# A change to a kernel

A Trainium2 kernel in Tile for eight cores. Each change is traced through the code before it is run; then its result is given, and at the end why.

## The inputs

From the reference program:

~~~python
kernel_name = 'mk_recurrent_d1_jaxref_r8_442af5'
~~~

The reference program's inputs, by name, type and shape, before any split over the cores:

~~~text
L0_attn_x: bfloat16 [2, 1024, 512]
L0_attn_Wq: bfloat16 [512, 512]
L0_attn_Wkv: bfloat16 [512, 256]
L0_attn_Wo: bfloat16 [512, 512]
L0_attn_bo: bfloat16 [512]
L0_ffn_gate_w: bfloat16 [1376, 512]
L0_ffn_up_w: bfloat16 [1376, 512]
L0_ffn_down_w: bfloat16 [512, 1376]
L0_ffn_gate_a: bfloat16 [16, 512]
L0_ffn_gate_b: bfloat16 [1376, 16]
L0_ffn_up_a: bfloat16 [16, 512]
L0_ffn_up_b: bfloat16 [1376, 16]
L0_ffn_down_a: bfloat16 [16, 1376]
L0_ffn_down_b: bfloat16 [512, 16]
~~~

## The kernel

This version passes the check below.

~~~python
from contextlib import ExitStack
import concourse.bass as bass
import concourse.tile as tile
from concourse import mybir
BF = mybir.dt.bfloat16
F16 = mybir.dt.float16
F32 = mybir.dt.float32
ALU = mybir.AluOpType
ACTF = mybir.ActivationFunctionType
AX = mybir.AxisListType
PSUM = bass.MemoryType.PSUM
D = 512
HID = 1376
SH = HID // 8
RANK = 16
NT = 11
SBW = 2 * 4 * SH + NT * 64
SHIFT = 152.0
EPS = 1e-5
FFN_SLOTS = (2, 3, 4) + tuple(range(6, 18))
GROUPS = [list(range(8))]
def input_shard_spec():
    return {}
def hw(t):
    return 128 if t < 10 else HID - 1280
def kernel(tc: tile.TileContext, ins: dict, outs: list) -> None:
    nc = tc.nc
    ins = {k: v[:] for k, v in ins.items()}
    x = ins["L0_attn_x"]
    out = outs[0][:]
    pid = nc.partition_id()
    c = pid % 4
    b = pid // 4
    with (
        tc.tile_pool(name="const", bufs=1) as cp,
        tc.tile_pool(name="work", bufs=2) as wp,
        tc.tile_pool(name="pp", bufs=8) as pp,
        tc.tile_pool(name="ps_s", bufs=3, space=PSUM) as ps_s,
        tc.tile_pool(name="ps_a", bufs=1, space=PSUM) as ps_a,
        tc.tile_pool(name="ps_m", bufs=1, space=PSUM) as ps_m,
        tc.manual_schedule(),
    ):
        ve, ac, gp, pe = nc.vector, nc.scalar, nc.gpsimd, nc.tensor
        xown = cp.tile([128, 2, 512], BF, name="xown")
        xv = x.rearrange("b (t i f) d -> b f i t d", t=2, i=128, f=4)
        nc.sync.dma_start(out=xown[:, 0, :], in_=xv[bass.ds(b, 1), bass.ds(c, 1), :, 0, :])
        ac.dma_start(out=xown[:, 1, :], in_=xv[bass.ds(b, 1), bass.ds(c, 1), :, 1, :])
        wkv = cp.tile([128, 4, 256], BF, name="wkv")
        nc.sync.dma_start(out=wkv[:], in_=ins["L0_attn_Wkv"].rearrange("(k p) n -> p k n", p=128))
        wq = cp.tile([128, 4, 512], BF, name="wq")
        gub = cp.tile([86, 2, 2, 16], BF, name="gub")
        gua = cp.tile([112, 2, 2, 512], BF, name="gua")
        dwa = cp.tile([80, HID], BF, name="dwa")
        db = cp.tile([64, 16], BF, name="db")
        ones_f = cp.tile([128, 128], F32, name="ones_f")
        zz = cp.tile([128, 512], BF, name="zz")
        ve.memset(ones_f[:], 1.0)
        ve.memset(zz[:], 0.0)
        ident_f = cp.tile([128, 128], F32, name="ident_f")
        rowi = cp.tile([128, 1], F32, name="rowi")
        gp.affine_select(
            out=ident_f[:], in_=ones_f[:], pattern=[[-1, 128]], compare_op=ALU.is_equal,
            fill=0.0, base=0, channel_multiplier=1,
        )
        for g in range(4):
            gp.iota(
                rowi[32 * g : 32 * g + 32, :], pattern=[[0, 1]], base=0, channel_multiplier=1,
                allow_small_or_imprecise_dtypes=True,
            )
        gp.memset(gua[64:96, :, :, :], 0.0)
        wo = cp.tile([128, 4, 512], BF, name="wo")
        bo = cp.tile([1, 512], BF, name="bo")
        def fsl(n):
            return ins[n][bass.ds(pid * SH, SH), :].rearrange("(f p) d -> p f d", p=86)
        nc.sync.dma_start(out=wq[:], in_=ins["L0_attn_Wq"].rearrange("(k p) n -> p k n", p=128))
        for a, n in enumerate(("gate", "up")):
            nc.sync.dma_start(out=gub[:, a, :, :], in_=fsl(f"L0_ffn_{n}_b"))
        for a, n in enumerate(("gate", "up")):
            nc.sync.dma_start(out=gua[0:86, a, :, :], in_=fsl(f"L0_ffn_{n}_w"))
            nc.sync.dma_start(out=gua[96:112, a, :, :], in_=ins[f"L0_ffn_{n}_a"].unsqueeze(1).to_broadcast([16, 2, 512]))
        nc.sync.dma_start(out=db[:], in_=ins["L0_ffn_down_b"][bass.ds(pid * 64, 64), :])
        for f in range(2):
            for r0, r1, src in (
                (0, 64, ins["L0_ffn_down_w"][bass.ds(pid * 64, 64), :]),
                (64, 80, ins["L0_ffn_down_a"]),
            ):
                nc.sync.dma_start(
                    out=dwa[r0:r1, f * 688 : f * 688 + 688].rearrange("p (r s) -> p r s", r=8),
                    in_=src.rearrange("p (r f s) -> f p r s", r=8, f=2)[f],
                )
        id16 = cp.tile([128, 128], F16, name="id16")
        idb = cp.tile([128, 128], BF, name="idb")
        rgu = cp.tile([112, 2, 2, 86], BF, name="rgu")
        rdn = cp.tile([80, 64], BF, name="rdn")
        onec = cp.tile([128, 1], BF, name="onec")
        gsend = cp.tile([128, 2], BF, name="gsend")
        onesb = cp.tile([1, 128], BF, name="onesb")
        epst = cp.tile([128, 1], F32, name="epst")
        mrow = cp.tile([128, 4, 32], F32, name="mrow")
        ve.memset(epst[:], EPS)
        for g in range(4):
            gp.iota(
                mrow[32 * g : 32 * g + 32, :, :], pattern=[[1, 4], [4, 32]], base=-g, channel_multiplier=-4,
                allow_small_or_imprecise_dtypes=True,
            )
        ve.memset(rgu[64:96, :, :, :], 0.0)
        wkvv = wkv[:].rearrange("p k (h g a e) -> p k h g a e", h=2, g=4, a=2)
        wk2 = cp.tile([128, 4, 4, 2, 16], BF, name="wk2")
        wv2 = cp.tile([128, 4, 2, 4, 16], BF, name="wv2")
        wq2 = cp.tile([128, 4, 4, 4, 2, 16], BF, name="wq2")
        wqv = wq[:].rearrange("p k (g h r e) -> p k h r g e", g=4, h=2, r=4)
        vaug = cp.tile([128, 2, 8, 4, 32], F16, name="vaug")
        vz = vaug[:].rearrange("p b j g e -> p (b j g) e")
        gp.memset(vz[:, :, 16:32], 0.0)
        gp.memset(vz[:, :, 16:17], 1.0)
        tab = cp.tile([128, 2, 5], F32, name="tab")
        sel = cp.tile([128, 2, 5], F32, name="sel")
        m4 = cp.tile([128, 4, 32], BF, name="m4")
        mask = cp.tile([128, 32], BF, name="mask")
        selv = cp.tile([128, 64], F16, name="selv")
        own, nown, e16, qb, qm = ([sel[:, h, i : i + 1] for h in range(2)] for i in range(5))
        half = (b, 1 - b)
        xnT = cp.tile([128, 4, 256], F16, name="xnT")
        kT = [[cp.tile([128, 4, 128], F16, name=f"kT{h}{q}") for q in range(2)] for h in range(2)]
        qT = [[cp.tile([128, 4, 128], F16, name=f"qT{h}{t}") for t in range(2)] for h in range(2)]
        stats = cp.tile([128, 2, 6], F32, name="stats")
        mv = cp.tile([128, 2, 2], F32, name="mv")
        sd = cp.tile([128, 2], F32, name="sd")
        rs = cp.tile([128, 2], F32, name="rs")
        kb = cp.tile([128, 2], F32, name="kb")
        kvs = cp.tile([128, 2, 2, 4, 32], F16, name="kvs")
        kraw = [cp.tile([128, 4, 8, 32], F16, name=f"kraw{t}") for t in range(2)]
        vraw = [cp.tile([128, 4, 8, 32], F16, name=f"vraw{t}") for t in range(2)]
        def busy(n, pool=ps_m, tag="m"):
            pz = pool.tile([128, 512], F32, name="pz", tag=tag)
            for _ in range(n):
                pe.matmul(pz[:], zz[:, 0:128], zz[:], start=True, stop=True)
        def place_wq():
            for h in range(2):
                for rep in range(4):
                    ve.tensor_copy(wq2[:, :, rep, :, bass.ds(half[h], 1), :].squeeze(3), wqv[:, :, h, rep])
        send = cp.tile([128, SBW], BF, name="send")
        wgu = cp.tile([128, 8, 2, 8, 86], BF, name="wgu")
        wdn = cp.tile([128, 8, NT, 64], BF, name="wdn")
        wguf = wgu[:].rearrange("p a f r s -> p a (f r s)")
        def prep_bt():
            pb = ps_s.tile([128, 4, 86], F32, name="mb", tag="S")
            for a in range(2):
                for f in range(2):
                    pe.matmul(
                        pb[96:112, 2 * a + f, :], gub[:, a, f, :], idb[0:86, 0:86], start=True, stop=True,
                        tile_position=(0, 96),
                    )
            ac.copy(rgu[96:112].rearrange("p a f s -> p (a f) s"), pb[96:112])
        def prep_bd():
            pb = ps_s.tile([128, 64], F32, name="mbd", tag="S")
            pe.matmul(pb[64:80], db[:], idb[0:64, 0:64], start=True, stop=True, tile_position=(0, 64))
            ac.copy(rdn[64:80], pb[64:80])
        def prep_gu(f):
            pw = ps_s.tile([128, 8, 128], F32, name="mw", tag="S")
            for a in range(2):
                for k in range(4):
                    pe.matmul(
                        pw[:, 4 * a + k, 0:86], gua[:, a, f, k * 128 : k * 128 + 128], rgu[:, a, f, :],
                        start=True, stop=True,
                    )
            ac.copy(
                send[:, 4 * SH * f : 4 * SH * (f + 1)].rearrange("p (a s) -> p a s", a=8), pw[:, :, 0:86]
            )
        def prep_dn():
            pd = ps_s.tile([128, 16, 64], F32, name="md", tag="S")
            for t in range(NT):
                m = hw(t)
                pe.matmul(pd[0:m, t, :], dwa[:, 128 * t : 128 * t + m], rdn[:], start=True, stop=True)
            ve.tensor_scalar(
                send[:, 8 * SH : SBW - 64], pd[:, 0:10].rearrange("p t d -> p (t d)"), 0.5, None, op0=ALU.mult
            )
            ve.tensor_scalar(send[0:96, SBW - 64 : SBW], pd[0:96, 10, :], 0.5, None, op0=ALU.mult)
        warm = cp.tile([128, 1], F32, name="warm")
        ve.tensor_copy(id16[:], ident_f[:])
        ve.tensor_copy(idb[:], ident_f[:])
        ve.tensor_copy(selv[:], id16[:, bass.ds(b * 64, 64)])
        ve.tensor_copy(rdn[0:64], idb[0:64, 0:64])
        ve.memset(send[96:128, SBW - 64 : SBW], 0.0)
        ve.tensor_scalar(tab[:, 0, 0:1], rowi[:], 16.0, None, op0=ALU.is_lt)
        ve.tensor_scalar(tab[:, 1, 0:1], rowi[:], 16.0, None, op0=ALU.is_ge)
        ve.tensor_scalar(tab[:, 0, 2:3], rowi[:], 16.0, None, op0=ALU.is_equal)
        ve.tensor_scalar(tab[:, 1, 2:3], rowi[:], 0.0, None, op0=ALU.is_equal)
        ve.tensor_scalar(tab[:, :, 1:2], tab[:, :, 0:1], -0.5, None, op0=ALU.mult)
        ve.tensor_scalar(tab[:, :, 3:4], tab[:, :, 2:3], -SHIFT, None, op0=ALU.mult)
        ve.tensor_scalar(tab[:, :, 4:5], tab[:, :, 2:3], -1.0, 1.0, op0=ALU.mult, op1=ALU.add)
        busy(8)
        def ln(t):
            ve.bn_stats(stats[:, t, :], xown[:, t, :])
            ve.bn_aggr(mv[:, t, :], stats[:, t, :])
            ac.activation(sd[:, t : t + 1], mv[:, t, 1:2], ACTF.Sqrt, bias=epst[:])
            if t == 0:
                for h in range(2):
                    ve.tensor_copy(sel[:, h : h + 1, :], tab[:, bass.ds(half[h], 1), :])
            ve.reciprocal(rs[:, t : t + 1], sd[:, t : t + 1])
            xn = wp.tile([128, 512], F16, name="xn")
            ve.tensor_scalar(
                xn[:], xown[:, t, :], mv[:, t, 0:1], rs[:, t : t + 1], op0=ALU.subtract, op1=ALU.mult
            )
            pt = ps_s.tile([128, 4, 128], F16, name="mt", tag="S")
            for k in range(4):
                pe.transpose(pt[:, k, :], xn[:, k * 128 : k * 128 + 128], id16[:])
            return pt
        def kv_mm(t, a):
            w = (wk2, wv2)[a]
            p_ = ps_s.tile([128, 128], F32, name="mk", tag="S")
            for k in range(4):
                pe.matmul(
                    p_[:], w[:, k].rearrange("p a b e -> p (a b e)"), xnT[:, k, 128 * t : 128 * t + 128],
                    start=k == 0, stop=k == 3,
                )
            (ac.copy if t else ve.tensor_copy)(kvs[:, a, t].rearrange("p j s -> p (j s)"), p_[:])
        pt0 = ln(0)
        pt1 = ln(1)
        ac.activation(warm[:], sd[:, 1:2], ACTF.Exp, scale=-1.0)
        for h in range(2):
            ve.tensor_copy(wk2[:, :, :, bass.ds(half[h], 1), :].squeeze(3), wkvv[:, :, h, :, 0, :])
        ve.tensor_copy(xnT[:, :, 0:128], pt0[:])
        for h in range(2):
            ve.tensor_copy(wv2[:, :, h, :, :], wkvv[:, :, h, :, 1, :])
        kv_mm(0, 0)
        kv_mm(0, 1)
        ve.tensor_copy(rgu[0:86].rearrange("p a f s -> p (a f) s"), idb[0:86, 0:86].unsqueeze(1).to_broadcast([86, 4, 86]))
        place_wq()
        ve.tensor_copy(xnT[:, :, 128:256], pt1[:])
        ve.tensor_scalar(m4[:], mrow[:], 0.0, None, op0=ALU.is_ge)
        ve.tensor_copy(mask[:].unsqueeze(1), m4[:, bass.ds(c, 1), :])
        ve.memset(onesb[:], 1.0)
        ve.memset(onec[:], 1.0)
        ve.memset(gsend[:], 0.0)
        qraw = cp.tile([128, 4, 128], F16, name="qraw")
        pqs = []
        def q_mm(t):
            if t == 0:
                pq = ps_a.tile([128, 4, 128], F32, name="mq0", tag="O")
            else:
                pq = ps_m.tile([128, 4, 128], F32, name="mq", tag="m")
            for rep in range(4):
                for k in range(4):
                    pe.matmul(
                        pq[:, rep, :], wq2[:, k, rep].rearrange("p g z e -> p (g z e)"),
                        xnT[:, k, 128 * t : 128 * t + 128], start=k == 0, stop=k == 3,
                    )
            if t == 0:
                ac.activation(qT[0][t][:], pq[:], ACTF.Identity, bias=qb[0], scale=qm[0])
                pqs.append(pq)
            else:
                ve.tensor_copy(qraw[:], pq[:])
        stack = ExitStack()
        landing = [kraw[0][:], vraw[0][:], wgu[:], kraw[1][:], vraw[1][:], wdn[:]]
        cc = stack.enter_context(tc.collective(replica_groups=GROUPS, shared_outs=landing, sems=7))
        def cast(n, dst, src, pattern):
            inc = cc.remote_dma_broadcast_einops(dst, src, remote_sem=cc.sems[n], repeat=pattern)
            return lambda: cc.wait_inc(cc.sems[n], inc, acquire=[dst])
        def cast_kv(t):
            return [cast(2 * t + a, (kraw, vraw)[a][t][:], kvs[:, a, t], "R p j s -> S p j R s") for a in range(2)]
        def cast_gu(f):
            return cast(
                4 + f, wgu[:, :, f], send[:, 4 * SH * f : 4 * SH * (f + 1)].rearrange("p (a s) -> p a s", a=8),
                "R p a s -> S p a R s",
            )
        def cast_dn():
            return cast(
                6, wdn[:], send[:, 8 * SH :].rearrange("p (t d) -> p t d", d=64), "R p t d -> S p R t d"
            )
        lands = cast_kv(0)
        q_mm(0)
        prep_bt()
        prep_gu(0)
        lands.append(cast_gu(0))
        kv_mm(1, 0)
        kv_mm(1, 1)
        prep_bd()
        prep_gu(1)
        lands += cast_kv(1)
        lands.append(cast_gu(1))
        def k_recv(h, q):
            eng = gp if q or h else ve
            if q == 0:
                ve.tensor_scalar(
                    kb[:, h : h + 1], kraw[0][:, 0, 4 * h, 0:1], nown[h], e16[h], op0=ALU.mult, op1=ALU.add
                )
            eng.tensor_scalar(
                kT[h][q][:].rearrange("p j (c s) -> p j c s", c=4),
                kraw[q][:, :, 4 * h : 4 * h + 4, :], own[h], kb[:, h : h + 1], op0=ALU.mult, op1=ALU.add,
            )
        def v_recv(q):
            pv = ps_m.tile([128, 2, 4, 64], F32, name="mvv", tag="m")
            for h in range(2):
                for jj in range(4):
                    pe.matmul(
                        pv[:, h, jj, :], vraw[q][:, jj, 4 * h : 4 * h + 4, :].rearrange("p c s -> p (c s)"),
                        selv[:], start=True, stop=True,
                    )
            for h in range(2):
                ve.tensor_copy(
                    vaug[:, h, 4 * q : 4 * q + 4, :, 0:16], pv[:, h].rearrange("p j (g e) -> p j g e", g=4)
                )
        def load_rest():
            gp.memset(wo[:, :, 0:1], 0.0)
            gp.memset(bo[:, 0:1], 0.0)
            for gl in range(2):
                for h in range(2):
                    nc.sync.dma_start(
                        out=wo[64 * gl : 64 * gl + 64, 2 * h : 2 * h + 2, :],
                        in_=ins["L0_attn_Wo"].rearrange("(gp gl h p) d -> gl h p gp d", gp=2, gl=2, h=2, p=64)[gl, h],
                    )
            nc.sync.dma_start(out=bo[:], in_=ins["L0_attn_bo"].unsqueeze(0))
        pending, late = [], []
        hid = cp.tile([128, NT + 1, 256], BF, name="hid")
        g2 = cp.tile([128, 2, 512], F32, name="g2")
        good = cp.tile([128, 4, 4, 4], F32, name="good")
        gsum = cp.tile([128, 2], F32, name="gsum")
        gall = cp.tile([128, 8, 2], BF, name="gall")
        goodn = cp.tile([1, 1], mybir.dt.int32, name="goodn")
        ctxT = [cp.tile([128, 4, 128], BF, name=f"ctx{t}") for t in range(2)]
        def ffn_up(tt):
            ts = slice(128 * tt, 128 * tt + 128)
            for u0 in range(0, NT, 2):
                nu = min(2, NT - u0)
                m = hw(u0)
                pg = ps_m.tile([128, 2, 2, 128], F32, name="mg", tag="m")
                for a in (1, 0):
                    for u in range(nu):
                        for k in range(4):
                            o = 128 * (u0 + u)
                            pe.matmul(
                                pg[0:m, a, u, :], wguf[:, 4 * a + k, o : o + m], xnT[:, k, ts],
                                start=k == 0, stop=k == 3,
                            )
                    if a == 1:
                        yield
                sb = wp.tile([128, 2, 2, 128], F32, name="sb")
                ve.tensor_copy(sb[0:m, :, 0:nu], pg[0:m, :, 0:nu])
                def post(u0=u0, nu=nu, m=m, sb=sb):
                    th = wp.tile([128, 2, 128], F32, name="th")
                    ac.activation(th[0:m, 0:nu], sb[0:m, 0, 0:nu], ACTF.Tanh, scale=0.5)
                    gu = wp.tile([128, 2, 128], F32, name="gu")
                    gp.tensor_tensor(gu[0:m, 0:nu], sb[0:m, 0, 0:nu], sb[0:m, 1, 0:nu], op=ALU.mult)
                    late.append(lambda: ve.scalar_tensor_tensor(
                        hid[0:m, u0 : u0 + nu, ts], th[0:m, 0:nu], 1.0, gu[0:m, 0:nu], op0=ALU.add, op1=ALU.mult
                    ))
                pending.append(post)
                yield
        def ffn_down(t):
            pf = ps_m.tile([128, 512], F32, name="mf", tag="m")
            for u in range(NT):
                m = hw(u)
                pe.matmul(
                    pf[:].rearrange("p (r d) -> p r d", r=8),
                    hid[0:m, u, t * 128 : t * 128 + 128],
                    wdn[0:m, :, u, :],
                    start=u == 0, stop=u == NT - 1,
                )
                if u % 2 and u < 10:
                    yield
            sb = wp.tile([128, 512], F32, name="sb2")
            (ac.copy if t else ve.tensor_copy)(sb[:], pf[:])
            def post():
                th = wp.tile([128, 512], F32, name="th2")
                ac.activation(th[:], sb[:], ACTF.Tanh, scale=0.5)
                late.append(lambda: ve.scalar_tensor_tensor(
                    g2[:, t, :], th[:], 1.0, sb[:], op0=ALU.add, op1=ALU.mult
                ))
            pending.append(post)
            yield
        every = [[cp.tile([128, 8, 256], BF, name=f"every{t}{q}") for q in range(2)] for t in range(2)]
        def wo_mm(t, us, first, last):
            if first:
                pos[t] = (ps_s if t else ps_m).tile([128, 512], F32, name="mo", tag="S" if t else "m")
                pe.matmul(pos[t][:], onesb[:], bo[:], start=True, stop=False)
            for u in us:
                pe.matmul(pos[t][:], ctxT[t][:, u, :], wo[:, u, :], start=False, stop=last and u == us[-1])
        pos = {}
        def finish(t, again=False):
            y = wp.tile([128, 512], F32, name="y")
            yo = wp.tile([128, 512], BF, name="yo")
            last = t == 1 and not again
            outs_ = [e[:] for e in every[t]] + ([gall[:]] if last else [])
            with tc.collective(replica_groups=GROUPS, shared_outs=outs_, sems=len(outs_)) as cc:
                incs = []
                if last:
                    ve.tensor_scalar(good[:], good[:], 0.0, None, op0=ALU.is_equal)
                    ve.tensor_reduce(gsum[:, 0:1], good[:].rearrange("p a b c -> p (a b c)"), axis=AX.X, op=ALU.add)
                    ve.tensor_copy(gsend[:, 0:1], gsum[:, 0:1])
                    ginc = cc.remote_dma_broadcast_einops(
                        gall[:], gsend[:], remote_sem=cc.sems[2], repeat="R p f -> S p R f"
                    )
                if not last:
                    ve.scalar_tensor_tensor(y[:], pos[t][:], 0.5, g2[:, t], op0=ALU.mult, op1=ALU.mult)
                for q in range(2):
                    qs = slice(256 * q, 256 * q + 256)
                    if last:
                        ve.scalar_tensor_tensor(y[:, qs], pos[t][:, qs], 0.5, g2[:, t, qs], op0=ALU.mult, op1=ALU.mult)
                    ve.tensor_tensor(yo[:, qs], y[:, qs], xown[:, t, qs], op=ALU.add)
                    incs.append(cc.remote_dma_broadcast_einops(
                        every[t][q][:], yo[:, qs], remote_sem=cc.sems[q], repeat="R p f -> S p R f"
                    ))
                for q in range(2):
                    cc.wait_inc(cc.sems[q], incs[q], acquire=[every[t][q][:]])
                if last:
                    cc.wait_inc(cc.sems[2], ginc, acquire=[gall[:]])
            for q in range(2):
                qs = slice(256 * q, 256 * q + 256)
                for bb in range(2):
                    (nc.sync if bb == 0 or t == 0 else nc.scalar).dma_start(
                        out=out[bb].rearrange("(t i c) d -> t i c d", t=2, i=128, c=4)[t][:, :, qs],
                        in_=every[t][q][:, 4 * bb : 4 * bb + 4, :],
                    )
        def sets_of(t):
            d = 4 * t
            out = []
            for h in range(2):
                out += [[(h, d, 0, 0)], [(h, d + 1, 32, 0), (h, d + 3, 96, 384)]]
                if h == 0:
                    out.append([(0, d + 2, 64, 0), (1, d + 2, 64, 256)])
                out += [[(h, j, 0, 0)] for j in range(d)]
            return out
        sets = [(t, ps) for t in range(2) for ps in sets_of(t)]
        left = {(t, h): 4 + 4 * t for t in range(2) for h in range(2)}
        Os = {}
        def scores(st):
            t, ps = st
            S = [ps_s.tile([128, 2, 512], F32, name="S", tag="S") for _ in range(2)]
            for h, j, i0, c0 in ps:
                n = 128 - i0
                for g in range(4):
                    pe.matmul(
                        S[g // 2][:, g % 2, c0 : c0 + 4 * n].rearrange("p (r n) -> p r n", r=4),
                        kT[h][j // 4][32 * g : 32 * g + 32, j % 4, :],
                        qT[h][t][32 * g : 32 * g + 32, :, i0:128],
                        start=True, stop=True,
                    )
            return S
        def expo(st, S):
            P = pp.tile([128, 2, 512], BF, name="P")
            ac.activation(P[:], S[:], ACTF.Exp, scale=0.25)
            return P
        def masks(st, P, eng2):
            t, ps = st
            for u, (h, j, i0, c0) in enumerate(ps):
                n = 128 - i0
                if j >= 4 * t:
                    dv = P[:, :, c0 : c0 + 4 * n].rearrange("p g (r n) -> p g r n", r=4)[:, :, :, 0:32]
                    (eng2 if u else ve).tensor_tensor(
                        dv, dv, mask[:].unsqueeze(1).unsqueeze(1).to_broadcast([128, 2, 4, 32]), op=ALU.mult
                    )
        def pv(t, part, Ps):
            h, j, i0, c0 = part
            full = 4 + 4 * t
            if left[t, h] == full:
                Os[t, h] = ps_a.tile([128, 4, 128], F32, name="O", tag="O")
            O, n = Os[t, h], 128 - i0
            for g in range(4):
                pe.matmul(
                    O[32 * g : 32 * g + 32, :, i0:128], vaug[:, h, j, g, :],
                    Ps[g // 2][:, g % 2, c0 : c0 + 4 * n].rearrange("p (r n) -> p r n", r=4),
                    start=left[t, h] == full, stop=left[t, h] == 1, tile_position=(0, 32 * g),
                )
            left[t, h] -= 1
            return left[t, h] == 0
        def norm_copy(t, h):
            osb = wp.tile([128, 4, 128], BF, name="osb")
            if (t, h) == (1, 1):
                ac.copy(osb[:, 0:2], Os[t, h][:, 0:2])
                ve.tensor_copy(osb[:, 2:4], Os[t, h][:, 2:4])
            else:
                ve.tensor_copy(osb[:], Os[t, h][:])
            return t, h, osb
        def norm_div(nm):
            t, h, osb = nm
            tp = ps_a.tile([128, 6, 128], BF, name="tp", tag="O")
            pt, pc = tp[:, 0:4], tp[:, 4:6]
            for r in range(4):
                pe.transpose(pt[:, r, :], osb[:, r, :], idb[:])
            R = wp.tile([128, 4, 4], F32, name="R")
            ptv = pt.rearrange("p r (g e) -> p r g e", g=4)
            L = wp.tile([128, 4, 4], F32, name="L")
            ve.tensor_scalar(L[:], ptv[:, :, :, 16], 2.0**-104, None, op0=ALU.max)
            ve.reciprocal(R[:], L[:])
            cq = wp.tile([128, 4, 4, 16], BF, name="cq")
            ve.tensor_tensor(
                cq[:].rearrange("p g r e -> p r g e"), ptv[:, :, :, 0:16],
                R[:].unsqueeze(3).to_broadcast([128, 4, 4, 16]), op=ALU.mult,
            )
            W = wp.tile([128, 4, 4], F32, name="W")
            gp.tensor_scalar(W[:], R[:], 2.0**-120, 2.0**102, op0=ALU.max, op1=ALU.min)
            gp.tensor_tensor(good[:, 2 * t + h], W[:], R[:], op=ALU.subtract)
            return t, h, cq, pc
        def norm_ctx(nm):
            t, h, cq, pc = nm
            for u in range(2):
                pe.transpose(pc[:, u, :], cq[:, 2 * u : 2 * u + 2].rearrange("p g r e -> p (g r e)"), idb[:])
            ve.tensor_copy(ctxT[t][:, 2 * h : 2 * h + 2, :], pc)
        def fill1():
            yield from ffn_up(0)
            yield from ffn_down(0)
            up1 = ffn_up(1)
            yield next(up1)
            yield next(up1)
            wo_mm(0, range(1), True, False)
            yield
            wo_mm(0, range(1, 4), False, True)
            finish(0)
            yield
            yield from up1
            yield from ffn_down(1)
        def exact():
            pos4 = cp.tile([128, 4], F32, name="pos4")
            cown = cp.tile([128, 1], F32, name="cown")
            later = cp.tile([128, 4, 4, 32], F32, name="later")
            gp.iota(pos4[:], pattern=[[1, 4]], base=0, channel_multiplier=0, allow_small_or_imprecise_dtypes=True)
            ve.tensor_copy(cown[:], pos4[:, bass.ds(c, 1)])
            gp.iota(
                later[:], pattern=[[128, 4], [1, 4], [4, 32]], base=0, channel_multiplier=-4,
                allow_small_or_imprecise_dtypes=True,
            )
            ve.tensor_scalar(later[:], later[:], cown[:], -1e30, op0=ALU.is_gt, op1=ALU.mult)
            lat = later[:].rearrange("p j f i -> p (j f i)")
            for t in range(2):
                w = 512 * (t + 1)
                for h in range(2):
                    cq = wp.tile([128, 4, 4, 16], BF, name="cq")
                    for g in range(4):
                        for r in range(4):
                            S = ps_s.tile([128, 1024], F32, name="Sx", tag="S")
                            for q in range(t + 1):
                                pe.matmul(
                                    S[:, 512 * q : 512 * q + 512], qT[h][t][32 * g : 32 * g + 32, r, :],
                                    kT[h][q][32 * g : 32 * g + 32].rearrange("p j n -> p (j n)"),
                                    start=True, stop=True,
                                )
                            ss = wp.tile([128, 1024], F32, name="ss")
                            if t:
                                ve.tensor_copy(ss[:, 0:512], S[:, 0:512])
                            ve.tensor_tensor(ss[:, w - 512 : w], S[:, w - 512 : w], lat, op=ALU.add)
                            mx = wp.tile([128, 2], F32, name="mx")
                            ve.tensor_reduce(mx[:, 0:1], ss[:, 0:w], axis=AX.X, op=ALU.max)
                            ve.tensor_scalar(mx[:, 1:2], mx[:, 0:1], -0.25, None, op0=ALU.mult)
                            px = wp.tile([128, 1024], BF, name="px")
                            ls = wp.tile([128, 2], F32, name="ls")
                            ac.activation(
                                px[:, 0:w], ss[:, 0:w], ACTF.Exp, bias=mx[:, 1:2], scale=0.25, accum_out=ls[:, 0:1]
                            )
                            ve.reciprocal(ls[:, 1:2], ls[:, 0:1])
                            tx = ps_s.tile([128, 8, 128], BF, name="tx", tag="S")
                            for j in range(w // 128):
                                pe.transpose(tx[:, j, :], px[:, 128 * j : 128 * j + 128], idb[:])
                            pxT = wp.tile([128, 8, 128], BF, name="pxT")
                            ve.tensor_copy(pxT[:, 0 : w // 128], tx[:, 0 : w // 128])
                            ox = ps_a.tile([128, 16], F32, name="ox", tag="O")
                            for j in range(w // 128):
                                pe.matmul(
                                    ox[:], pxT[:, j, :], vaug[:, h, j, g, 0:16], start=j == 0, stop=j == w // 128 - 1
                                )
                            ve.tensor_scalar(cq[:, g, r, :], ox[:], ls[:, 1:2], None, op0=ALU.mult)
                    pcx = ps_a.tile([128, 2, 128], BF, name="pcx", tag="O")
                    for u in range(2):
                        pe.transpose(pcx[:, u, :], cq[:, 2 * u : 2 * u + 2].rearrange("p g r e -> p (g r e)"), idb[:])
                    ve.tensor_copy(ctxT[t][:, 2 * h : 2 * h + 2, :], pcx[:])
                wo_mm(t, range(4), True, True)
                finish(t, again=True)
        prep_dn()
        lands.append(cast_dn())
        for land in lands:
            land()
        stack.close()
        k_recv(0, 0)
        k_recv(1, 0)
        f1 = fill1()
        def flush(q):
            for f in q:
                f()
            q.clear()
        def between(n):
            if n == 0:
                q_mm(1)
                k_recv(0, 1)
                k_recv(1, 1)
                for h in range(2):
                    gp.tensor_scalar(qT[h][1][:], qraw[:], qm[h], qb[h], op0=ALU.mult, op1=ALU.add)
            elif n == 1:
                v_recv(0)
                busy(1, ps_a, "O")
            elif n == 3:
                load_rest()
            elif n == 5:
                v_recv(1)
        todo, old, nm, stage = [], None, None, 0
        other = []
        def do_pv():
            nonlocal nm, stage
            while todo:
                t, part, Ps = todo.pop(0)
                if pv(t, part, Ps):
                    nm, stage = norm_copy(t, part[0]), 1
                    break
        for n, st in enumerate(sets):
            S = scores(st)
            P0 = expo(st, S[0])
            if n == 0:
                ve.tensor_scalar(qT[1][0][:], pqs[0][:], qm[1], qb[1], op0=ALU.mult, op1=ALU.add)
            if stage == 3:
                norm_ctx(nm)
            if old is not None:
                for P in old[1]:
                    masks(old[0], P, gp if n > 3 else ve)
            flush(pending)
            P1 = expo(st, S[1])
            if n == 2:
                do_pv()
            between(n)
            if n in FFN_SLOTS:
                next(f1, None)
            if stage == 3:
                stage = 0
                do_pv()
            elif stage == 2:
                nm = norm_div(nm)
            if n in FFN_SLOTS:
                next(f1, None)
            if old is not None:
                (t, ps), Ps = old
                for part in ps:
                    (other if part[0] != ps[0][0] else todo).append((t, part, Ps))
                if ps[0][:2] == (1, 4 * t):
                    todo.extend(other)
                    other.clear()
                if stage != 2 and n != 1:
                    do_pv()
            flush(late)
            stage += stage > 0
            old = (st, (P0, P1))
        flush(pending)
        flush(late)
        todo.append((1, old[0][1][0], old[1]))
        do_pv()
        next(f1, None)
        next(f1, None)
        nm = norm_div(nm)
        for _ in f1:
            flush(pending)
            flush(late)
        flush(pending)
        wo_mm(1, range(2), True, False)
        norm_ctx(nm)
        flush(late)
        wo_mm(1, range(2, 4), False, True)
        finish(1)
        pgc = ps_a.tile([1, 16], F32, name="gc", tag="O")
        pe.matmul(pgc[:], onec[:], gall[:].rearrange("p r f -> p (r f)"), start=True, stop=True)
        ve.tensor_reduce(gsum[0:1, 1:2], pgc[:], axis=AX.X, op=ALU.add)
        ve.tensor_copy(goodn[:], gsum[0:1, 1:2])
        total = nc.values_load(goodn[:], min_val=0, max_val=8 * 128 * 64)
        with tc.If(total < 8 * 128 * 64):
            exact()
~~~

## The check

Each version is built for the chip and then run in the instruction-level simulator with its race detector on. The run must end, and the outputs must be finite and agree with the reference within bounds. A version can fail by a data race, a semaphore race, a deadlock, NaN or inf, wrong values, a read of memory that it has not written, or a refusal by the build. The simulator fills memory that was never written with NaN and refuses most reads of bytes that still belong to an earlier tile. Tile gives a tile its slot at its first write; tiles of one tag take their slots in the order in which the code first writes them, while other ready work may be reordered; a deadlock over slots is found when the kernel is built.

## Change 1, to the kernel above

~~~diff
--- before.py
+++ after.py
@@ -78,16 +78,6 @@
         for a, n in enumerate(("gate", "up")):
             nc.sync.dma_start(out=gua[0:86, a, :, :], in_=fsl(f"L0_ffn_{n}_w"))
             nc.sync.dma_start(out=gua[96:112, a, :, :], in_=ins[f"L0_ffn_{n}_a"].unsqueeze(1).to_broadcast([16, 2, 512]))
-        nc.sync.dma_start(out=db[:], in_=ins["L0_ffn_down_b"][bass.ds(pid * 64, 64), :])
-        for f in range(2):
-            for r0, r1, src in (
-                (0, 64, ins["L0_ffn_down_w"][bass.ds(pid * 64, 64), :]),
-                (64, 80, ins["L0_ffn_down_a"]),
-            ):
-                nc.sync.dma_start(
-                    out=dwa[r0:r1, f * 688 : f * 688 + 688].rearrange("p (r s) -> p r s", r=8),
-                    in_=src.rearrange("p (r f s) -> f p r s", r=8, f=2)[f],
-                )
         id16 = cp.tile([128, 128], F16, name="id16")
         idb = cp.tile([128, 128], BF, name="idb")
         rgu = cp.tile([112, 2, 2, 86], BF, name="rgu")
@@ -176,6 +166,19 @@
                 send[:, 8 * SH : SBW - 64], pd[:, 0:10].rearrange("p t d -> p (t d)"), 0.5, None, op0=ALU.mult
             )
             ve.tensor_scalar(send[0:96, SBW - 64 : SBW], pd[0:96, 10, :], 0.5, None, op0=ALU.mult)
+        def load_down():
+            gp.memset(dwa[:, 0:1], 0.0)
+            gp.memset(dwa[:, 688:689], 0.0)
+            nc.sync.dma_start(out=db[:], in_=ins["L0_ffn_down_b"][bass.ds(pid * 64, 64), :])
+            for f in range(2):
+                for r0, r1, src in (
+                    (0, 64, ins["L0_ffn_down_w"][bass.ds(pid * 64, 64), :]),
+                    (64, 80, ins["L0_ffn_down_a"]),
+                ):
+                    nc.sync.dma_start(
+                        out=dwa[r0:r1, f * 688 : f * 688 + 688].rearrange("p (r s) -> p r s", r=8),
+                        in_=src.rearrange("p (r f s) -> f p r s", r=8, f=2)[f],
+                    )
         warm = cp.tile([128, 1], F32, name="warm")
         ve.tensor_copy(id16[:], ident_f[:])
         ve.tensor_copy(idb[:], ident_f[:])
@@ -190,13 +193,11 @@
         ve.tensor_scalar(tab[:, :, 3:4], tab[:, :, 2:3], -SHIFT, None, op0=ALU.mult)
         ve.tensor_scalar(tab[:, :, 4:5], tab[:, :, 2:3], -1.0, 1.0, op0=ALU.mult, op1=ALU.add)
         busy(8)
-        def ln(t):
+        def stat(t):
             ve.bn_stats(stats[:, t, :], xown[:, t, :])
             ve.bn_aggr(mv[:, t, :], stats[:, t, :])
             ac.activation(sd[:, t : t + 1], mv[:, t, 1:2], ACTF.Sqrt, bias=epst[:])
-            if t == 0:
-                for h in range(2):
-                    ve.tensor_copy(sel[:, h : h + 1, :], tab[:, bass.ds(half[h], 1), :])
+        def normed(t):
             ve.reciprocal(rs[:, t : t + 1], sd[:, t : t + 1])
             xn = wp.tile([128, 512], F16, name="xn")
             ve.tensor_scalar(
@@ -206,6 +207,7 @@
             for k in range(4):
                 pe.transpose(pt[:, k, :], xn[:, k * 128 : k * 128 + 128], id16[:])
             return pt
+        pkv = {}
         def kv_mm(t, a):
             w = (wk2, wv2)[a]
             p_ = ps_s.tile([128, 128], F32, name="mk", tag="S")
@@ -214,19 +216,28 @@
                     p_[:], w[:, k].rearrange("p a b e -> p (a b e)"), xnT[:, k, 128 * t : 128 * t + 128],
                     start=k == 0, stop=k == 3,
                 )
-            (ac.copy if t else ve.tensor_copy)(kvs[:, a, t].rearrange("p j s -> p (j s)"), p_[:])
-        pt0 = ln(0)
-        pt1 = ln(1)
-        ac.activation(warm[:], sd[:, 1:2], ACTF.Exp, scale=-1.0)
+            pkv[t, a] = p_
+        def kv_evac(t, a):
+            (ac.copy if t or a else ve.tensor_copy)(kvs[:, a, t].rearrange("p j s -> p (j s)"), pkv[t, a][:])
+        stat(0)
+        for h in range(2):
+            ve.tensor_copy(sel[:, h : h + 1, :], tab[:, bass.ds(half[h], 1), :])
+        pt0 = normed(0)
         for h in range(2):
             ve.tensor_copy(wk2[:, :, :, bass.ds(half[h], 1), :].squeeze(3), wkvv[:, :, h, :, 0, :])
         ve.tensor_copy(xnT[:, :, 0:128], pt0[:])
+        kv_mm(0, 0)
+        stat(1)
+        ac.activation(warm[:], sd[:, 1:2], ACTF.Exp, scale=-1.0)
+        ve.tensor_copy(rgu[0:86].rearrange("p a f s -> p (a f) s"), idb[0:86, 0:86].unsqueeze(1).to_broadcast([86, 4, 86]))
         for h in range(2):
             ve.tensor_copy(wv2[:, :, h, :, :], wkvv[:, :, h, :, 1, :])
-        kv_mm(0, 0)
+        kv_evac(0, 0)
         kv_mm(0, 1)
-        ve.tensor_copy(rgu[0:86].rearrange("p a f s -> p (a f) s"), idb[0:86, 0:86].unsqueeze(1).to_broadcast([86, 4, 86]))
+        prep_bt()
         place_wq()
+        kv_evac(0, 1)
+        pt1 = normed(1)
         ve.tensor_copy(xnT[:, :, 128:256], pt1[:])
         ve.tensor_scalar(m4[:], mrow[:], 0.0, None, op0=ALU.is_ge)
         ve.tensor_copy(mask[:].unsqueeze(1), m4[:, bass.ds(c, 1), :])
@@ -269,12 +280,13 @@
                 6, wdn[:], send[:, 8 * SH :].rearrange("p (t d) -> p t d", d=64), "R p t d -> S p R t d"
             )
         lands = cast_kv(0)
+        load_down()
         q_mm(0)
-        prep_bt()
         prep_gu(0)
         lands.append(cast_gu(0))
-        kv_mm(1, 0)
-        kv_mm(1, 1)
+        for a in range(2):
+            kv_mm(1, a)
+            kv_evac(1, a)
         prep_bd()
         prep_gu(1)
         lands += cast_kv(1)
@@ -565,12 +577,12 @@
                     ve.tensor_copy(ctxT[t][:, 2 * h : 2 * h + 2, :], pcx[:])
                 wo_mm(t, range(4), True, True)
                 finish(t, again=True)
+        k_recv(0, 0)
         prep_dn()
         lands.append(cast_dn())
         for land in lands:
             land()
         stack.close()
-        k_recv(0, 0)
         k_recv(1, 0)
         f1 = fill1()
         def flush(q):
~~~

### Trace

1. The diff, hunk by hunk.
 - The seven sync-queue loads of `db` and `dwa` (one for `db`, four for `dwa`, issued before `id16`) are removed from the early load block.
 - `load_down()` is defined: two `gp.memset` of one column each of `dwa`, then the same DMAs.
 - `ln(t)` is split into `stat(t)` and `normed(t)`; the copy into `sel` leaves it.
 - `kv_mm` stores its PSUM tile in `pkv`; `kv_evac(t, a)` copies to `kvs`, on ScalarE when `t or a`.
 - The LN / KV order is rearranged; `prep_bt()` moves before `place_wq()`; `normed(1)` comes after `kv_evac(0, 1)`. PSUM tag "S", 3 slots.
 - `load_down()` follows `cast_kv(0)`; `kv_mm(1, a)` and `kv_evac(1, a)` alternate.
 - `k_recv(0, 0)` moves from after `stack.close()` to before `prep_dn()`. It touches `kraw[0]`, `kb`, `kT[0][0]`.

 The count of removed loads needs correcting: one `db` load plus 2 × 2 `dwa` loads is five, not seven. `load_down` has the same five.

2. `load_down` operands. `dwa` is [80, 1376] BF; `dwa[:, 0:1]` and `dwa[:, 688:689]` are SBUF memsets on GpSimd over 80 partitions from partition 0, which is legal. The DMAs write columns f·688 to f·688+687: f = 0 gives 0..687, f = 1 gives 688..1375, rows 0..63 and 64..79. All 80 × 1376 elements get real data, and the zeros in columns 0 and 688 are overwritten by DMAs whose overlap Tile tracks. `prep_bd()` reads `db` and `prep_dn()` reads `dwa`; both are called later than `load_down()`. The writers precede the readers under the same names.

3. `sel` and its users. `stat(0)` does not read `sel`. The two copies into `sel` follow `tab`'s last writes and precede `q_mm` (`qb`, `qm`) and `k_recv` (`own`, `nown`, `e16`). The indices `half[0] = b` and `half[1] = 1 - b` cover both rows. Closed.

4. Is any statistic read before it is made? `stat(0)` writes `mv[:, 0]` and `sd[:, 0:1]`; `normed(0)` reads them. `stat(1)` writes column 1 before `warm` reads `sd[:, 1:2]`, and `normed(1)` comes last. `rs` is written inside `normed`. These are in order.

5. Slots of tag "S", three of them. First writes in order: `mt` of `normed(0)`, `mk` of (0,0), `mk` of (0,1), `mb` of `prep_bt`, `mt` of `normed(1)`. `mk`(0,1) takes the third slot. `mb` needs the slot of the first `mt`, whose reader, the copy to `xnT[:, :, 0:128]`, is earlier in the code. The second `mt` needs `mk`(0,0), read by `kv_evac(0, 0)` on VectorE, which is earlier. The next tile, `mw` in `prep_gu(0)`, needs a free slot too; `mk`(0,1) is evacuated by `kv_evac(0, 1)` on ScalarE, also earlier. Later, `kv_mm(1,0)` and `kv_mm(1,1)` need free slots; `mb` is read by `ac.copy(rgu[96:112]...)` and the second `mt` by the copy to `xnT[:, :, 128:256]`, both earlier in the code. No slot waits on something written later in the code.

6. `prep_bt` reads `gub` and `idb` and writes PSUM partitions 96..111, then `rgu[96:112]`. `idb` is written before `busy(8)`, `gub` by the early loads. `rgu[0:86]` is written before `prep_gu(0)`, and rows 64..95 are zeroed before that copy, so rows 86..95 stay zero. Closed.

7. `kvs` for the sends. `cast_kv(0)` reads `kvs[:, 0, 0]` and `kvs[:, 1, 0]`, both evacuated earlier. `cast_kv(1)` follows both `kv_evac(1, a)`. Closed.

8. The moved `k_recv(0, 0)`. It runs `ve.tensor_scalar(kb[:, 0:1], kraw[0][:, 0, 0, 0:1], nown[0], e16[0], ...)` and then, with `eng = ve` because q = 0 and h = 0, reads `kraw[q][:, :, 0:4, :]`, that is 4 × 4 × 32 elements of all 128 partitions. Who writes those bytes? `kraw[0]` has no local memset or load. It is `landing[0]`, filled by `cast(0, kraw[0][:], kvs[:, 0, 0], ...)`: every core broadcasts its part into slice R of each receiver's buffer, and the arrival is counted on `cc.sems[0]`.

9. Which wait covers that arrival? `cast` returns `lambda: cc.wait_inc(cc.sems[n], inc, acquire=[dst])`. It is stored in `lands` and called only by `for land in lands: land()`. In the old order that loop and `stack.close()` stood before `k_recv(0, 0)`. In the new order the code reads `k_recv(0, 0)`, `prep_dn()`, `lands.append(cast_dn())`, the loop, `stack.close()`, `k_recv(1, 0)`. So the VectorE read of `kraw[0]` stands ahead of the only wait on `cc.sems[0]`, and ahead of the acquire that ties `kraw[0]` to it.

10. Does anything else order the read after the arrivals? VectorE's own preceding work is the `xnT` copy, `m4`, `mask`, and the memsets of `onesb`, `onec`, `gsend`; `q_mm(0)` and `kv_evac(1, a)` evacuate on ScalarE. None follows from a peer's write. A local dependency on this core's own send could cover the send only, since slices R of the other seven cores come from their queues. The Trainium skill's DMA page says that the ordering available to an author is the completion semaphore, and that an intermediate count does not tell which bytes have landed. Here the semaphore is not waited on at all before the read.

11. With real numbers: for b = 0 the read covers slices 4h..4h+3 = 0..3, the parts of cores 0 to 3. On core 5 all four are remote. VectorE reaches the read soon after `gsend`'s memset, while the DMA page gives roughly 2 µs fixed cost per DMA. The likely timing is that the bytes are still unwritten and hold NaN. Whatever the timing, the peer's write and this read have no order.

12. `k_recv(1, 0)` remains after the loop and `stack.close()`, so its `kraw[0]` read is covered. `cast_dn` still follows `prep_dn`, which writes `send[:, 8 * SH :]`. No second fault shows there.

13. Weighing. The load move, the LN split and the "S" slot order hold. The one fault is the read of `kraw[0]` before `cc.wait_inc(cc.sems[0], ...)`. The unordered pair, remote write against VectorE read, exists on every schedule; reading unwritten NaN bytes is its likely symptom but depends on timing. The forecast is a failure as a data race on `kraw[0]`, with an unwritten read as the nearest alternative.

Verdict before the run: it fails with a data race (chance of passing: 4 in 100).

### Result

The version failed with a data race.

~~~text
concourse.bass_interp.WorkerRaceCondition: Worker process crashed during simulation: 1 (exit code 1), 2 (exit code 1), 4 (exit code 1), 5 (exit code 1), 6 (exit code 1), 8 (exit code 1)
Worker 1 raised bass_rust.RaceCondition: Multi-core race on kraw0_193: prior op issued by core 0, current op issued by core 0 (detected on core 0)
READ(kraw0_193) without proper synchronization with prior op WRITE(kraw0_193) that updates collective_0_88 to 2, but this READ only waited on collective_0_88 >= 0.
Prior Instruction I-289 :  PL RemoteDMABroadcastHostgenTriggerAnt wait:S[monotonic_255]>=R[Pool_monotonic_255_cnt] out=[dt.float16@kraw0_193_set:[[1024, 128], [1, 1024]]] in=[dt.float16@kvs_192_set:[[512, 128], [1, 128]]] contiguous_bytes=64 remote_sem=101 remote_sem_name=collective_0_88 local_sem_update=SyncUpdate(sync_type='semaphore', id=122, ant_name='DMAHOSTGEN1_88', update_mode='sem-add-imm', update_value=16, update_reg=None) src_stride_d=0 src_stride_i=262144 src_stride_j=64 dst_stride_s=64 dst_stride_i=262144 dst_stride_j=512 dim_i=128 dim_j=4 dst_shared=False cce=0 cce_dtype=0 replica [cut]
Current Instruction I-367 : DVE TensorScalarPtr wait:S[DMAHOSTGEN0_88]>=16 out=[dt.float32@kb_191_set:[[2, 128], [1, 1]]] in=[dt.float16@kraw0_193_set:[[1024, 128], [1, 1]], dt.float32@sel_174_set+1:[[10, 128], [1, 1]], dt.float32@sel_174_set+2:[[10, 128], [1, 1]]] op0=AluOpType.mult reverse0=False op1=AluOpType.add reverse1=False apply_transpose=False is_tensor_scalar_addr=False is_scalar_tensor_tensor=False is_tensor_tensor_scan=False negate_second_output=False  update:S[DVE_88]++1 layer=timed_kernel
Prior Instruction Traceback:
File "kernel.py", line 282, in kernel
lands = cast_kv(0)
File "kernel.py", line 272, in cast_kv
return [cast(2 * t + a, (kraw, vraw)[a][t][:], kvs[:, a, t], "R p j s -> S p j R s") for a in range(2)]
File "kernel.py", line 269, in cast
inc = cc.remote_dma_broadcast_einops(dst, src, remote_sem=cc.sems[n]
~~~

## Trying a fix

Step 9 of the trace found this: the message's I-367 reads kraw0_193 having waited only for collective_0_88 >= 0, against I-289, whose write takes it to 2. A repair must declare the first entry of lands before k_recv(0, 0), which keeps that call ahead of prep_dn().

~~~diff
--- before.py
+++ after.py
@@ -578,4 +578,5 @@
                 wo_mm(t, range(4), True, True)
                 finish(t, again=True)
+        lands.pop(0)()
         k_recv(0, 0)
         prep_dn()
~~~

The first entry of lands acquires kraw[0], so both VectorE reads in k_recv(0, 0) wait for the full count, and pop leaves each other wait declared once. The new risk is a cycle, since prep_dn() and cast_dn() now follow a VectorE wait. The sends of kvs[:, 0, 0] need nothing later on any core, so none closes. A refusal of a read before stack.close(), or a hidden fault in the rearranged start, remains possible. Chance of passing: 85 in 100.

The patched version passed the check.

The run confirms that one early announcement ahead of `k_recv(0, 0)` closes the race, and that no cycle or refusal follows before `stack.close()`; it was not run on a chip. The patch cures the fault, adds no order beyond the needed wait and gives up no part of the change. The change placed VectorE's copies in `prep_dn()` behind `k_recv(0, 0)`; with the patch they therefore also come after the arrival of `kraw[0]`. The other reads of landing buffers follow the loop.

## Why change 1 failed

The rule, settled from the tools' source: `cc.wait_inc` executes nothing by default. It announces a count, and this core's later reads and writes of its `acquire=` buffers wait for that count, so code order decides.

In the kernel before the change, `k_recv(0, 0)` came after the `land()` loop and was held by the acquire of `kraw[0]`.

On a chip the fault does harm: VectorE can read `kraw[0]` before the peers' parts land, and the Trainium skill's DMA page says that the full completion count is what shows the data has landed. Wrong values there are likely.

The trace in hindsight. The forecast of a data race was right. Steps 9 and 10 decided it, and the message bears both out.

Step 9 is loose in "the only wait on `cc.sems[0]`": `wait_inc` executes no wait there; it announces a count, which the end of the kernel also awaits.

Step 11's slices 0..3 are right, but its condition "for b = 0" is needless and does not fit its example: the slices follow h = 0 on every core, and core 5 has b = 5 // 4 = 1. The printed pair is core 0's own broadcast against core 0's read, so not even a remote sender was needed for the report.

Step 12 stands; the patched version keeps `k_recv(1, 0)` after `stack.close()`. Step 13's count of one fault agrees with the pass of the patched version, which mends nothing else.

To carry over. When a consumer of a remote push is moved earlier, check that `cc.wait_inc` with that buffer in `acquire=` is still called before it: the announcement protects only later accesses.
